# GRU recurrence kernel: gate activations moved into PSUM, update-gate and output accumulators reduced to one bank each, projection and residual work rescheduled

A Trainium2 kernel in raw Bass, reviewed for correctness before it was run.

## The reference

~~~python
import numpy as np
import jax
import jax.numpy as jnp
def _softmax(x, axis=-1):
    return jax.nn.softmax(x, axis=axis)
def _gelu(x):
    return jax.nn.gelu(x, approximate=True)
def _silu(x):
    return jax.nn.silu(x)
def _sigmoid(x):
    return jax.nn.sigmoid(x)
def _layernorm(x, axis=-1, eps=1e-05):
    m = jnp.mean(x, axis=axis, keepdims=True)
    v = jnp.var(x, axis=axis, keepdims=True)
    return (x - m) / jnp.sqrt(v + eps)
def _scatter_add(tgt, idx, src, axis=0):
    return tgt.at[idx].add(src)
def _segment_sum(src, seg, n):
    return jax.ops.segment_sum(src, seg, n)
kernel_name = 'mk_cond_resid_d1_seqx_r4_8652c8'
def setup_inputs(seed: int=0):
    np.random.seed(seed)
    _w = jnp.asarray
    def _rec_inputs():
        import jax
        import jax.numpy as jnp
        _rk = jax.random.key(seed)
        x = 0.0001044 + 1 * jax.random.normal(jax.random.fold_in(_rk, 1), (32, 256, 256), jnp.float32)
        _lenS = 256 - jax.random.randint(jax.random.fold_in(_rk, 7), (32,), 0, max(1, 256 // 4) + 1, jnp.int32)
        _lenS2 = 256 - jax.random.randint(jax.random.fold_in(_rk, 8), (32,), 0, max(1, 256 // 4) + 1, jnp.int32)
        cond_1024 = 0.00141218 + 0.997886 * jax.random.normal(jax.random.fold_in(_rk, 11), (32, 256), jnp.float32)
        return (x, cond_1024)
    x, cond_1024 = _rec_inputs()
    def _L0_cond_setup():
        import jax, jax.numpy as jnp
        import numpy as np
        B, T, C = (64, 128, 256)
        key = jax.random.key(seed)
        ks = jax.random.split(key, 17)
        s_in = 1.0 / np.sqrt(C)
        def lin(kw, kb, fan_in):
            s = 1.0 / np.sqrt(fan_in)
            W = jax.random.uniform(kw, (C, fan_in), jnp.float32, -s, s)
            b = jax.random.uniform(kb, (C,), jnp.float32, -s, s)
            return (W, b)
        Wxz, bxz = lin(ks[0], ks[1], C)
        Whz, bhz = lin(ks[2], ks[3], C)
        Wxr, bxr = lin(ks[4], ks[5], C)
        Whr, bhr = lin(ks[6], ks[7], C)
        Wxh, bxh = lin(ks[8], ks[9], C)
        Whh, bhh = lin(ks[10], ks[11], C)
        Whq, bhq = lin(ks[12], ks[13], C)
        X = jax.random.normal(ks[14], (B, T, C), jnp.float32)
        h0 = jax.random.normal(ks[15], (B, C), jnp.float32)
        return {'X': X, 'h0': h0, 'Wxz': Wxz, 'bxz': bxz, 'Whz': Whz, 'bhz': bhz, 'Wxr': Wxr, 'bxr': bxr, 'Whr': Whr, 'bhr': bhr, 'Wxh': Wxh, 'bxh': bxh, 'Whh': Whh, 'bhh': bhh, 'Whq': Whq, 'bhq': bhq}
    _L0_cond_all = _L0_cond_setup()
    _L0_cond_in = {k: v for k, v in _L0_cond_all.items() if k in ('Wxz', 'bxz', 'Whz', 'bhz', 'Wxr', 'bxr', 'Whr', 'bhr', 'Wxh', 'bxh', 'Whh', 'bhh', 'Whq', 'bhq')}
    del _L0_cond_all
    return {'x': x, 'cond_1024': cond_1024, 'L0_cond_Wxz': _L0_cond_in['Wxz'], 'L0_cond_bxz': _L0_cond_in['bxz'], 'L0_cond_Whz': _L0_cond_in['Whz'], 'L0_cond_bhz': _L0_cond_in['bhz'], 'L0_cond_Wxr': _L0_cond_in['Wxr'], 'L0_cond_bxr': _L0_cond_in['bxr'], 'L0_cond_Whr': _L0_cond_in['Whr'], 'L0_cond_bhr': _L0_cond_in['bhr'], 'L0_cond_Wxh': _L0_cond_in['Wxh'], 'L0_cond_bxh': _L0_cond_in['bxh'], 'L0_cond_Whh': _L0_cond_in['Whh'], 'L0_cond_bhh': _L0_cond_in['bhh'], 'L0_cond_Whq': _L0_cond_in['Whq'], 'L0_cond_bhq': _L0_cond_in['bhq']}
def reference(x, cond_1024, L0_cond_Wxz, L0_cond_bxz, L0_cond_Whz, L0_cond_bhz, L0_cond_Wxr, L0_cond_bxr, L0_cond_Whr, L0_cond_bhr, L0_cond_Wxh, L0_cond_bxh, L0_cond_Whh, L0_cond_bhh, L0_cond_Whq, L0_cond_bhq):
    import jax
    import jax.numpy as jnp
    def _L0_cond_ref(X, h0, Wxz, bxz, Whz, bhz, Wxr, bxr, Whr, bhr, Wxh, bxh, Whh, bhh, Whq, bhq):
        import jax, jax.numpy as jnp
        import numpy as np
        B, T, C = (64, 128, 256)
        Xz = jnp.einsum('btc,hc->tbh', X, Wxz) + bxz
        Xr = jnp.einsum('btc,hc->tbh', X, Wxr) + bxr
        Xh = jnp.einsum('btc,hc->tbh', X, Wxh) + bxh
        def step(H, xs):
            xz, xr, xh = xs
            Z = jax.nn.sigmoid(xz + H @ Whz.T + bhz)
            R = jax.nn.sigmoid(xr + H @ Whr.T + bhr)
            H_tilda = jnp.tanh(xh + R * H @ Whh.T + bhh)
            H_new = Z * H + (1.0 - Z) * H_tilda
            Y = H_new @ Whq.T + bhq
            return (H_new, Y)
        _, Ys = jax.lax.scan(step, h0, (Xz, Xr, Xh))
        return jnp.transpose(Ys, (1, 0, 2))
    x = x + _L0_cond_ref(x, cond_1024, L0_cond_Wxz, L0_cond_bxz, L0_cond_Whz, L0_cond_bhz, L0_cond_Wxr, L0_cond_bxr, L0_cond_Whr, L0_cond_bhr, L0_cond_Wxh, L0_cond_bxh, L0_cond_Whh, L0_cond_bhh, L0_cond_Whq, L0_cond_bhq)
    return x
_drawn_inputs = setup_inputs
def setup_inputs(seed=0):
    import zlib
    import numpy as np
    out = dict(_drawn_inputs(seed))
    spreads = {}
    factors = {'L0_cond_bxz': 21.65,
     'L0_cond_Whz': 3.845,
     'L0_cond_bhz': 23.279,
     'L0_cond_Wxr': 8.0,
     'L0_cond_bxr': 64.0,
     'L0_cond_Whr': 40.972,
     'L0_cond_bhr': 64.0,
     'L0_cond_bxh': 3.155,
     'L0_cond_bhh': 3.53}
    for name, (base, spread) in spreads.items():
        noise = np.random.default_rng([zlib.crc32(name.encode()), seed]).standard_normal(out[name].shape)
        drawn = base * np.exp(spread * noise) if base else spread * noise
        out[name] = jnp.asarray(drawn.astype(out[name].dtype))
    for name, factor in factors.items():
        out[name] = (out[name] * factor).astype(out[name].dtype)
    return out
~~~

## The kernel before

This version passed the check below.

~~~python
import concourse.bass as bass
from concourse import mybir
from contextlib import ExitStack
B = 32
T = 256
C = 256
P = 128
K = C // P
NQ = P // B
CS = 2
NC = T // CS
W = CS * B
SLOTS = 2 * CS
NIT = NC // 2
PAD = 2
DMA = 16
R, N, Z = range(3)
ROUNDS = 24
WCOLS = 192
AHEAD = [((1, 0),)] + [((0, 0), (1, 0), (1, 1))] * (SLOTS - 1)
def gru_kernel(nc, xt, xr, h0t, wx, whz, whr, whh, whq, bxh, bq, out):
    fp32 = mybir.dt.float32
    bf16 = mybir.dt.bfloat16
    ALU = mybir.AluOpType
    ACT = mybir.ActivationFunctionType
    ctx = ExitStack()
    with ctx:
        def sb(name, shape, dt=fp32):
            return ctx.enter_context(nc.sbuf_tensor(name, shape, dt))
        def banks(name, n):
            return ctx.enter_context(nc.psum_tensor(name, [P, n, 512], fp32))
        def sem(name):
            return ctx.enter_context(nc.semaphore(name))
        wx_sb = sb("wx_sb", [P, 3, K, C])
        whz_sb = sb("whz_sb", [P, K, C])
        whr_sb = sb("whr_sb", [P, K, C])
        whh_sb = sb("whh_sb", [P, K, C])
        whq_sb = sb("whq_sb", [P, K, C])
        bxh_sb = sb("bxh_sb", [P, 2, K, 3])
        b_sb = sb("b_sb", [P, K, 3])
        bq_sb = sb("bq_sb", [P, P])
        ones_sb = sb("ones_sb", [P, WCOLS], bf16)
        act_warm = sb("act_warm", [1, 1])
        res_seen = sb("res_seen", [1, 1])
        xt_sb = sb("xt_sb", [P, 2, K, W])
        xres_sb = sb("xres_sb", [P, 2, P])
        o_sb = sb("o_sb", [P, 2, P])
        h_sb = sb("h_sb", [P, K, SLOTS, B])
        r_sb = sb("r_sb", [P, K, B])
        rh_sb = sb("rh_sb", [P, K, B])
        z_sb = sb("z_sb", [P, K, B])
        zh_sb = sb("zh_sb", [P, K, B])
        c_sb = sb("c_sb", [P, K, B])
        u_sb = sb("u_sb", [P, K, B])
        r_ps = banks("r_ps", K)
        c_ps = banks("c_ps", K)
        z_ps = [banks(f"z_ps{p}", 1) for p in range(2)]
        y_ps = [banks(f"y_ps{p}", 1) for p in range(2)]
        s_wx = [sem(f"s_wx{gate}") for gate in (R, N, Z)]
        s_whz = sem("s_whz")
        s_whr = sem("s_whr")
        s_whh = sem("s_whh")
        s_whq = sem("s_whq")
        s_b = sem("s_b")
        s_bq = sem("s_bq")
        s_init = sem("s_init")
        s_xt = [sem(f"s_xt{p}") for p in range(2)]
        s_rows = [sem(f"s_rows{p}") for p in range(2)]
        s_ones = sem("s_ones")
        s_warm = sem("s_warm")
        s_bias = sem("s_bias")
        s_seed0 = sem("s_seed0")
        s_seed_r = sem("s_seed_r")
        s_seed_c = sem("s_seed_c")
        s_seed_z = sem("s_seed_z")
        s_seed_y = sem("s_seed_y")
        s_xt_used = sem("s_xt_used")
        s_r_ps = [sem(f"s_r_ps{o}") for o in range(K)]
        s_z_ps = sem("s_z_ps")
        s_c_ps = [sem(f"s_c_ps{o}") for o in range(K)]
        s_y_ps = sem("s_y_ps")
        s_r = [sem(f"s_r{o}") for o in range(K)]
        s_z = sem("s_z")
        s_c = [sem(f"s_c{o}") for o in range(K)]
        s_rh = [sem(f"s_rh{k}") for k in range(K)]
        s_u = [sem(f"s_u{k}") for k in range(K)]
        s_h = [sem(f"s_h{k}") for k in range(K)]
        s_zh = sem("s_zh")
        s_res = sem("s_res")
        block = ctx.enter_context(nc.Block())
        @block.sync
        def _(sp):
            sp.dma_start(xt_sb[:, 0], xt[PAD]).then_inc(s_xt[0], DMA)
            for gate in (R, N, Z):
                sp.dma_start(wx_sb[:, gate], wx[gate]).then_inc(s_wx[gate], DMA)
            sp.dma_start(xt_sb[:, 1], xt[PAD + 1]).then_inc(s_xt[1], DMA)
            sp.dma_start(bq_sb[:], bq).then_inc(s_bq, DMA)
            sp.dma_start(whq_sb[:], whq).then_inc(s_whq, DMA)
            for p in range(2):
                sp.dma_start(xres_sb[:, p], xr[p]).then_inc(s_rows[p], DMA)
            with sp.Fori(0, NIT) as i:
                for p in range(2):
                    c = i * 2 + p
                    sp.wait_ge(s_xt_used, c + 1)
                    sp.dma_start(xt_sb[:, p], xt[c + 2 + PAD]).then_inc(s_xt[p], DMA)
                    sp.wait_ge(s_res, c * CS + 2 * CS)
                    sp.dma_start(out[c], o_sb[:, p]).then_inc(s_rows[p], DMA)
                    sp.dma_start(xres_sb[:, p], xr[c + PAD]).then_inc(s_rows[p], DMA)
            for p in range(2):
                sp.wait_ge(s_res, (NC + p + 2) * CS)
                sp.dma_start(out[NC + p], o_sb[:, p]).then_inc(s_rows[p], DMA)
            for p in range(2):
                sp.wait_ge(s_xt[p], DMA * (NIT + 1))
                sp.wait_ge(s_rows[p], DMA * 2 * (NIT + 1))
        @block.scalar
        def _(act):
            act.dma_start(bxh_sb[:], bxh).then_inc(s_b, DMA)
            act.dma_start(h_sb[:, :, SLOTS - 1], h0t).then_inc(s_init, DMA)
            act.dma_start(whr_sb[:], whr).then_inc(s_whr, DMA)
            act.dma_start(whz_sb[:], whz).then_inc(s_whz, DMA)
            act.dma_start(whh_sb[:], whh).then_inc(s_whh, DMA)
            act.wait_ge(s_ones, 1)
            nc.scalar.activation(act_warm[:], ones_sb[0:1, 0:1], ACT.Sigmoid)
            def seed(ps, gate):
                return nc.scalar.copy(ps, b_sb[:, :, gate:gate + 1].to_broadcast([P, K, W]))
            def z_view(p):
                return z_ps[p][:, 0, 0:K * W].rearrange("p (o c) -> p o c", o=K)
            def seed_y(p):
                return nc.scalar.copy(y_ps[p][:, 0, 0:P], bq_sb[:])
            act.wait_ge(s_bias, 1)
            act.wait_ge(s_warm, 1)
            seed(r_ps[:, :, 0:W], R).then_inc(s_seed0, 1)
            seed(c_ps[:, :, 0:W], N).then_inc(s_seed0, 1)
            seed(c_ps[:, :, W:2 * W], N).then_inc(s_seed_c, CS)
            seed(z_view(0), Z).then_inc(s_seed0, 1)
            seed(z_view(1), Z).then_inc(s_seed_z, CS)
            act.wait_ge(s_warm, 2)
            act.wait_ge(s_bq, DMA)
            act.wait_ge(s_whq, DMA)
            seed_y(1).then_inc(s_seed_y, CS)
            with act.Fori(0, NIT) as i:
                for u in range(SLOTS):
                    t = i * SLOTS + u
                    p, s = divmod(u, CS)
                    here = slice(B * u, B * u + B)
                    for o in range(K):
                        act.wait_ge(s_r_ps[o], t + 1)
                        nc.scalar.activation(r_sb[:, o], r_ps[:, o, here], ACT.Sigmoid).then_inc(s_r[o], 1)
                    if s == 0:
                        seed(r_ps[:, :, W * (1 - p):W * (1 - p) + W], R).then_inc(s_seed_r, CS)
                    act.wait_ge(s_z_ps, t + 1)
                    nc.scalar.activation(z_sb[:], z_view(p)[:, :, B * s:B * s + B], ACT.Sigmoid).then_inc(s_z, 1)
                    if s == CS - 1:
                        act.wait_ge(s_res, t + CS)
                        seed_y(p).then_inc(s_seed_y, CS)
                    for o in range(K):
                        act.wait_ge(s_c_ps[o], t + 1)
                        nc.scalar.activation(c_sb[:, o], c_ps[:, o, here], ACT.Tanh).then_inc(s_c[o], 1)
                    if s == CS - 1:
                        act.wait_ge(s_xt[p], (i + 2) * DMA)
                        for o in range(K):
                            act.wait_ge(s_c[o], t + 1)
                        seed(c_ps[:, :, W * p:W * p + W], N).then_inc(s_seed_c, CS)
                        seed(z_view(p), Z).then_inc(s_seed_z, CS)
        @block.vector
        def _(dve):
            nc.vector.memset(ones_sb[:], 1.0).then_inc(s_ones, 1)
            dve.wait_ge(s_b, DMA)
            nc.vector.tensor_tensor(b_sb[:], bxh_sb[:, 0], bxh_sb[:, 1], ALU.add).then_inc(s_bias, 1)
            dve.wait_ge(s_init, DMA)
            for k in range(K):
                nc.vector.memset(u_sb[:, k], 0.0).then_inc(s_u[k], 1)
                nc.vector.memset(h_sb[:, k, CS], 0.0).then_inc(s_h[k], 1)
            nc.vector.memset(res_seen[:], 0.0).then_inc(s_res, CS)
            def residual(p, chunk, row_dmas):
                dve.wait_ge(s_rows[p], row_dmas)
                dve.wait_ge(s_y_ps, chunk + PAD + 1)
                nc.vector.tensor_tensor(o_sb[:, p], y_ps[p][:, 0, 0:P], xres_sb[:, p], ALU.add).then_inc(s_res, CS)
            with dve.Fori(0, NIT) as i:
                for u in range(SLOTS):
                    t = i * SLOTS + u
                    p, s = divmod(u, CS)
                    old = h_sb[:, :, (u - 1) % SLOTS]
                    new = h_sb[:, :, u]
                    for k in range(K):
                        dve.wait_ge(s_r[k], t + 1)
                        if u > 0:
                            dve.wait_ge(s_h[k], t + 1)
                        nc.vector.tensor_tensor(rh_sb[:, k], r_sb[:, k], old[:, k], ALU.mult).then_inc(s_rh[k], 1)
                    dve.wait_ge(s_z, t + 1)
                    nc.vector.tensor_tensor(zh_sb[:], z_sb[:], old, ALU.mult).then_inc(s_zh, 1)
                    for k in range(K):
                        dve.wait_ge(s_c[k], t + 1)
                        nc.vector.scalar_tensor_tensor(u_sb[:, k], z_sb[:, k], 1.0, c_sb[:, k],
                                                       ALU.subtract, ALU.mult, reverse0=True).then_inc(s_u[k], 1)
                    dve.wait_ge(s_zh, t + 1)
                    for k in range(K):
                        dve.wait_ge(s_u[k], t + 2)
                        nc.vector.tensor_tensor(new[:, k], zh_sb[:, k], u_sb[:, k], ALU.add).then_inc(s_h[k], 1)
                    if s == 0:
                        residual(p, i * 2 + p - PAD, i * (2 * DMA) + DMA)
            for p in range(2):
                residual(p, NC + p - PAD, NIT * (2 * DMA) + DMA)
        @block.tensor
        def _(pe):
            def mm(ps, weights, moving, start=False, **kw):
                return nc.tensor.matmul(ps, weights, moving, start=start, stop=False, skip_group_check=True, **kw)
            def columns(ps, cols, w, k, o, moving, start=False):
                for j in range(NQ):
                    last = mm(ps[B * j:B * j + B, cols], w[:, k, P * o + B * j:P * o + B * j + B], moving,
                              start=start, tile_position=(0, B * j))
                return last
            def x_piece(p, gate, piece):
                o, k = divmod(piece, K)
                if gate == Z:
                    ps, cols = z_ps[p][:, 0], slice(W * o, W * o + W)
                else:
                    ps, cols = (r_ps if gate == R else c_ps)[:, o], slice(W * p, W * p + W)
                return columns(ps, cols, wx_sb[:, gate], k, o, xt_sb[:, p, k])
            def y_piece(p, k):
                for j in range(NQ):
                    half, step = divmod(j, CS)
                    last = mm(y_ps[p][B * j:B * j + B, 0, 0:P], h_sb[:, k, CS * p + step], whq_sb[:, k, P * half:P * half + P],
                              tile_position=(0, B * j))
                return last
            def r_part(u, k, o, moving):
                return columns(r_ps[:, o], slice(B * u, B * u + B), whr_sb, k, o, moving)
            warm_banks = [ps[:, o] for ps in (r_ps, c_ps) for o in range(K)]
            warm_banks += [ps[p][:, 0] for ps in (z_ps, y_ps) for p in range(2)]
            pe.wait_ge(s_ones, 1)
            for ps in warm_banks:
                warm = mm(ps[:, 0:P], ones_sb[:, 0:P], ones_sb[:, 0:P], start=True)
            warm.then_inc(s_warm, 1)
            spare = y_ps[1][:, 0, 2 * P:2 * P + WCOLS]
            for n in range(ROUNDS):
                for j in range(NQ):
                    warm = mm(spare[B * j:B * j + B], ones_sb[:, B * j:B * j + B], ones_sb[:], start=True,
                              tile_position=(0, B * j))
                if n == ROUNDS - 2:
                    warm.then_inc(s_y_ps, 1)
            warm.then_inc(s_warm, 1)
            pe.wait_ge(s_xt[0], DMA)
            for gate in (R, N, Z):
                pe.wait_ge(s_seed0, gate + 1)
                if gate == N:
                    pe.wait_ge(s_seed_c, CS)
                pe.wait_ge(s_wx[gate], DMA)
                for o in range(K):
                    for k in range(K):
                        ps = z_ps[0][:, 0, W * o:W * o + W] if gate == Z else (r_ps if gate == R else c_ps)[:, o, 0:W]
                        last = mm(ps, wx_sb[:, gate, k, P * o:P * o + P], xt_sb[:, 0, k])
            last.then_inc(s_xt_used, 1)
            pe.wait_ge(s_whr, DMA)
            pe.wait_ge(s_init, DMA)
            for k, o in AHEAD[0]:
                r_part(0, k, o, h_sb[:, k, SLOTS - 1])
            pe.wait_ge(s_whz, DMA)
            pe.wait_ge(s_whh, DMA)
            pe.wait_ge(s_xt[1], DMA)
            with pe.Fori(0, NIT) as i:
                for u in range(SLOTS):
                    t = i * SLOTS + u
                    p, s = divmod(u, CS)
                    q = 1 - p
                    old = h_sb[:, :, (u - 1) % SLOTS]
                    pieces = (2 * s, 2 * s + 1)
                    if u == 0:
                        pe.wait_ge(s_u[1], t + 1)
                        r_part(u, 1, 0, u_sb[:, 1])
                        pe.wait_ge(s_h[0], t + 1)
                        r_part(u, 0, 0, old[:, 0]).then_inc(s_r_ps[0], 1)
                        r_part(u, 0, 1, old[:, 0])
                        pe.wait_ge(s_h[1], t + 1)
                        r_part(u, 1, 1, old[:, 1]).then_inc(s_r_ps[1], 1)
                    else:
                        pe.wait_ge(s_u[0], t + 1)
                        r_part(u, 0, 0, u_sb[:, 0])
                        pe.wait_ge(s_u[1], t + 1)
                        r_part(u, 1, 0, u_sb[:, 1]).then_inc(s_r_ps[0], 1)
                        r_part(u, 1, 1, u_sb[:, 1])
                        pe.wait_ge(s_h[0], t + 1)
                        r_part(u, 0, 1, old[:, 0]).then_inc(s_r_ps[1], 1)
                    if s == 0:
                        pe.wait_ge(s_seed_c, t + 1)
                    x_piece(q, N, pieces[0])
                    if u > 0:
                        pe.wait_ge(s_h[1], t + 1)
                    for o in range(K):
                        for k in range(K):
                            z_mm = columns(z_ps[p][:, 0], slice(W * o + B * s, W * o + B * s + B), whz_sb, k, o, old[:, k])
                    z_mm.then_inc(s_z_ps, 1)
                    x_piece(q, N, pieces[1])
                    if s == 0:
                        pe.wait_ge(s_seed_z, t + 1)
                    x_piece(q, Z, pieces[0])
                    for k in range(K):
                        pe.wait_ge(s_rh[k], t + 1)
                        for o in range(K):
                            c_mm = columns(c_ps[:, o], slice(B * u, B * u + B), whh_sb, k, o, rh_sb[:, k])
                            if k == K - 1:
                                c_mm.then_inc(s_c_ps[o], 1)
                    x_piece(q, Z, pieces[1])
                    if s == 0:
                        pe.wait_ge(s_seed_r, t + 1)
                    for piece in pieces:
                        x_mm = x_piece(q, R, piece)
                    if s == CS - 1:
                        x_mm.then_inc(s_xt_used, 1)
                    pe.wait_ge(s_zh, t + 1)
                    for k, o in AHEAD[(u + 1) % SLOTS]:
                        r_part((u + 1) % SLOTS, k, o, zh_sb[:, k])
                    if s == 0:
                        pe.wait_ge(s_seed_y, t + 1)
                    y_mm = y_piece(q, s)
                    if s == CS - 1:
                        y_mm.then_inc(s_y_ps, 1)
            pe.wait_ge(s_seed_y, T + 1)
            for k in range(K):
                pe.wait_ge(s_h[k], T + 1)
            for k in range(K):
                y_mm = y_piece(1, k)
            y_mm.then_inc(s_y_ps, 1)
def kernel(x, cond_1024, L0_cond_Wxz, L0_cond_bxz, L0_cond_Whz, L0_cond_bhz, L0_cond_Wxr, L0_cond_bxr,
           L0_cond_Whr, L0_cond_bhr, L0_cond_Wxh, L0_cond_bxh, L0_cond_Whh, L0_cond_bhh, L0_cond_Whq,
           L0_cond_bhq):
    import numpy as np
    import concourse.bacc as bacc
    from concourse.bass_utils import run_bass_kernel_spmd
    def contraction_first(w):
        return np.asarray(w).T.reshape(K, P, C).transpose(1, 0, 2)
    x = np.asarray(x)
    def gate_biases(*b):
        return np.stack([np.asarray(v) for v in b]).reshape(3, K, P).transpose(2, 1, 0)
    chunks = x.transpose(2, 1, 0).reshape(K, P, NC, W).transpose(2, 1, 0, 3)
    rows = x.reshape(B, NC, CS, K, P).transpose(1, 3, 2, 0, 4).reshape(NC, P, P)
    arrays = {
        "xt": np.pad(chunks, ((PAD, PAD), (0, 0), (0, 0), (0, 0))),
        "xr": np.pad(rows, ((PAD, 0), (0, 0), (0, 0))),
        "h0t": np.asarray(cond_1024).T.reshape(K, P, B).transpose(1, 0, 2),
        "wx": np.stack([contraction_first(w) for w in (L0_cond_Wxr, L0_cond_Wxh, L0_cond_Wxz)]),
        "whz": contraction_first(L0_cond_Whz),
        "whr": contraction_first(L0_cond_Whr),
        "whh": contraction_first(L0_cond_Whh),
        "whq": contraction_first(L0_cond_Whq),
        "bxh": np.stack([gate_biases(L0_cond_bxr, L0_cond_bxh, L0_cond_bxz),
                         gate_biases(L0_cond_bhr, L0_cond_bhh, L0_cond_bhz)], axis=1),
        "bq": np.repeat(np.asarray(L0_cond_bhq).reshape(K, P), CS * B, axis=0),
    }
    nc = bacc.Bacc("TRN2", target_bir_lowering=False, num_devices=1)
    args, feed = [], {}
    for name, a in arrays.items():
        a = np.ascontiguousarray(a)
        feed[f"in_{name}_dram"] = a
        args.append(nc.dram_tensor(f"in_{name}_dram", a.shape, mybir.dt.from_np(a.dtype),
                                   kind="ExternalInput").ap())
    args.append(nc.dram_tensor("out_dram", (NC + PAD, P, P), mybir.dt.float32, kind="ExternalOutput").ap())
    gru_kernel(nc, *args)
    r = run_bass_kernel_spmd(nc, [feed], core_ids=[0])
    rows = r.results[0]["out_dram"][PAD:]
    return rows.reshape(NC, K, CS, B, P).transpose(3, 0, 2, 1, 4).reshape(B, T, C)
~~~

## The change

The change writes the reset-gate sigmoid and the candidate tanh to a two-bank PSUM tensor, `act_ps`, so that ScalarE writes to its nearer memory and VectorE reads one operand from PSUM. To free those banks, both update-gate chunks share one `z_ps` bank and the output projection uses one `y_ps` bank, with the last chunk's projection held in spare columns of the first `r_ps` bank (`y_end`). The residual add moves to the start of each chunk. The input-projection pieces are redistributed around the recurrent matmuls, with new waits that keep the engines apart on the shared banks.

~~~diff
--- before.py
+++ after.py
@@ -40,23 +40,22 @@
         b_sb = sb("b_sb", [P, K, 3])
         bq_sb = sb("bq_sb", [P, P])
         ones_sb = sb("ones_sb", [P, WCOLS], bf16)
         act_warm = sb("act_warm", [1, 1])
-        res_seen = sb("res_seen", [1, 1])
         xt_sb = sb("xt_sb", [P, 2, K, W])
         xres_sb = sb("xres_sb", [P, 2, P])
         o_sb = sb("o_sb", [P, 2, P])
         h_sb = sb("h_sb", [P, K, SLOTS, B])
-        r_sb = sb("r_sb", [P, K, B])
         rh_sb = sb("rh_sb", [P, K, B])
         z_sb = sb("z_sb", [P, K, B])
         zh_sb = sb("zh_sb", [P, K, B])
-        c_sb = sb("c_sb", [P, K, B])
         u_sb = sb("u_sb", [P, K, B])
         r_ps = banks("r_ps", K)
         c_ps = banks("c_ps", K)
-        z_ps = [banks(f"z_ps{p}", 1) for p in range(2)]
-        y_ps = [banks(f"y_ps{p}", 1) for p in range(2)]
+        z_ps = banks("z_ps", 1)
+        y_ps = banks("y_ps", 1)
+        act_ps = banks("act_ps", K)
+        y_end = r_ps[:, 0, CS * W:CS * W + P]
         s_wx = [sem(f"s_wx{gate}") for gate in (R, N, Z)]
         s_whz = sem("s_whz")
         s_whr = sem("s_whr")
         s_whh = sem("s_whh")
@@ -76,8 +75,9 @@
         s_seed_y = sem("s_seed_y")
         s_xt_used = sem("s_xt_used")
         s_r_ps = [sem(f"s_r_ps{o}") for o in range(K)]
         s_z_ps = sem("s_z_ps")
+        s_xz_ps = sem("s_xz_ps")
         s_c_ps = [sem(f"s_c_ps{o}") for o in range(K)]
         s_y_ps = sem("s_y_ps")
         s_r = [sem(f"s_r{o}") for o in range(K)]
         s_z = sem("s_z")
@@ -102,13 +102,13 @@
                 for p in range(2):
                     c = i * 2 + p
                     sp.wait_ge(s_xt_used, c + 1)
                     sp.dma_start(xt_sb[:, p], xt[c + 2 + PAD]).then_inc(s_xt[p], DMA)
-                    sp.wait_ge(s_res, c * CS + 2 * CS)
+                    sp.wait_ge(s_res, c * CS + CS)
                     sp.dma_start(out[c], o_sb[:, p]).then_inc(s_rows[p], DMA)
                     sp.dma_start(xres_sb[:, p], xr[c + PAD]).then_inc(s_rows[p], DMA)
             for p in range(2):
-                sp.wait_ge(s_res, (NC + p + 2) * CS)
+                sp.wait_ge(s_res, (NC + p + 1) * CS)
                 sp.dma_start(out[NC + p], o_sb[:, p]).then_inc(s_rows[p], DMA)
             for p in range(2):
                 sp.wait_ge(s_xt[p], DMA * (NIT + 1))
                 sp.wait_ge(s_rows[p], DMA * 2 * (NIT + 1))
@@ -123,11 +123,9 @@
             nc.scalar.activation(act_warm[:], ones_sb[0:1, 0:1], ACT.Sigmoid)
             def seed(ps, gate):
                 return nc.scalar.copy(ps, b_sb[:, :, gate:gate + 1].to_broadcast([P, K, W]))
             def z_view(p):
-                return z_ps[p][:, 0, 0:K * W].rearrange("p (o c) -> p o c", o=K)
-            def seed_y(p):
-                return nc.scalar.copy(y_ps[p][:, 0, 0:P], bq_sb[:])
+                return z_ps[:, 0, K * W * p:K * W * p + K * W].rearrange("p (o c) -> p o c", o=K)
             act.wait_ge(s_bias, 1)
             act.wait_ge(s_warm, 1)
             seed(r_ps[:, :, 0:W], R).then_inc(s_seed0, 1)
             seed(c_ps[:, :, 0:W], N).then_inc(s_seed0, 1)
@@ -135,33 +133,34 @@
             seed(z_view(0), Z).then_inc(s_seed0, 1)
             seed(z_view(1), Z).then_inc(s_seed_z, CS)
             act.wait_ge(s_warm, 2)
             act.wait_ge(s_bq, DMA)
+            nc.scalar.copy(y_end, bq_sb[:]).then_inc(s_seed0, 1)
             act.wait_ge(s_whq, DMA)
-            seed_y(1).then_inc(s_seed_y, CS)
             with act.Fori(0, NIT) as i:
                 for u in range(SLOTS):
                     t = i * SLOTS + u
                     p, s = divmod(u, CS)
                     here = slice(B * u, B * u + B)
                     for o in range(K):
                         act.wait_ge(s_r_ps[o], t + 1)
-                        nc.scalar.activation(r_sb[:, o], r_ps[:, o, here], ACT.Sigmoid).then_inc(s_r[o], 1)
+                        nc.scalar.activation(act_ps[:, o, 0:B], r_ps[:, o, here], ACT.Sigmoid).then_inc(s_r[o], 1)
                     if s == 0:
                         seed(r_ps[:, :, W * (1 - p):W * (1 - p) + W], R).then_inc(s_seed_r, CS)
                     act.wait_ge(s_z_ps, t + 1)
                     nc.scalar.activation(z_sb[:], z_view(p)[:, :, B * s:B * s + B], ACT.Sigmoid).then_inc(s_z, 1)
-                    if s == CS - 1:
+                    if s == 0:
                         act.wait_ge(s_res, t + CS)
-                        seed_y(p).then_inc(s_seed_y, CS)
+                        nc.scalar.copy(y_ps[:, 0, 0:P], bq_sb[:]).then_inc(s_seed_y, CS)
                     for o in range(K):
                         act.wait_ge(s_c_ps[o], t + 1)
-                        nc.scalar.activation(c_sb[:, o], c_ps[:, o, here], ACT.Tanh).then_inc(s_c[o], 1)
+                        nc.scalar.activation(act_ps[:, o, B:2 * B], c_ps[:, o, here], ACT.Tanh).then_inc(s_c[o], 1)
                     if s == CS - 1:
                         act.wait_ge(s_xt[p], (i + 2) * DMA)
                         for o in range(K):
                             act.wait_ge(s_c[o], t + 1)
                         seed(c_ps[:, :, W * p:W * p + W], N).then_inc(s_seed_c, CS)
+                        act.wait_ge(s_xz_ps, t + 1)
                         seed(z_view(p), Z).then_inc(s_seed_z, CS)
         @block.vector
         def _(dve):
             nc.vector.memset(ones_sb[:], 1.0).then_inc(s_ones, 1)
@@ -170,38 +169,37 @@
             dve.wait_ge(s_init, DMA)
             for k in range(K):
                 nc.vector.memset(u_sb[:, k], 0.0).then_inc(s_u[k], 1)
                 nc.vector.memset(h_sb[:, k, CS], 0.0).then_inc(s_h[k], 1)
-            nc.vector.memset(res_seen[:], 0.0).then_inc(s_res, CS)
-            def residual(p, chunk, row_dmas):
+            def residual(ps, p, chunk, row_dmas):
                 dve.wait_ge(s_rows[p], row_dmas)
                 dve.wait_ge(s_y_ps, chunk + PAD + 1)
-                nc.vector.tensor_tensor(o_sb[:, p], y_ps[p][:, 0, 0:P], xres_sb[:, p], ALU.add).then_inc(s_res, CS)
+                nc.vector.tensor_tensor(o_sb[:, p], ps, xres_sb[:, p], ALU.add).then_inc(s_res, CS)
             with dve.Fori(0, NIT) as i:
                 for u in range(SLOTS):
                     t = i * SLOTS + u
                     p, s = divmod(u, CS)
                     old = h_sb[:, :, (u - 1) % SLOTS]
                     new = h_sb[:, :, u]
+                    if s == 0:
+                        residual(y_ps[:, 0, 0:P], p, i * 2 + p - PAD, i * (2 * DMA) + DMA)
                     for k in range(K):
                         dve.wait_ge(s_r[k], t + 1)
                         if u > 0:
                             dve.wait_ge(s_h[k], t + 1)
-                        nc.vector.tensor_tensor(rh_sb[:, k], r_sb[:, k], old[:, k], ALU.mult).then_inc(s_rh[k], 1)
+                        nc.vector.tensor_tensor(rh_sb[:, k], act_ps[:, k, 0:B], old[:, k], ALU.mult).then_inc(s_rh[k], 1)
                     dve.wait_ge(s_z, t + 1)
                     nc.vector.tensor_tensor(zh_sb[:], z_sb[:], old, ALU.mult).then_inc(s_zh, 1)
                     for k in range(K):
                         dve.wait_ge(s_c[k], t + 1)
-                        nc.vector.scalar_tensor_tensor(u_sb[:, k], z_sb[:, k], 1.0, c_sb[:, k],
+                        nc.vector.scalar_tensor_tensor(u_sb[:, k], z_sb[:, k], 1.0, act_ps[:, k, B:2 * B],
                                                        ALU.subtract, ALU.mult, reverse0=True).then_inc(s_u[k], 1)
                     dve.wait_ge(s_zh, t + 1)
                     for k in range(K):
                         dve.wait_ge(s_u[k], t + 2)
                         nc.vector.tensor_tensor(new[:, k], zh_sb[:, k], u_sb[:, k], ALU.add).then_inc(s_h[k], 1)
-                    if s == 0:
-                        residual(p, i * 2 + p - PAD, i * (2 * DMA) + DMA)
-            for p in range(2):
-                residual(p, NC + p - PAD, NIT * (2 * DMA) + DMA)
+            for p, ps in enumerate((y_ps[:, 0, 0:P], y_end)):
+                residual(ps, p, NC + p - PAD, NIT * (2 * DMA) + DMA)
         @block.tensor
         def _(pe):
             def mm(ps, weights, moving, start=False, **kw):
                 return nc.tensor.matmul(ps, weights, moving, start=start, stop=False, skip_group_check=True, **kw)
@@ -212,27 +210,27 @@
                 return last
             def x_piece(p, gate, piece):
                 o, k = divmod(piece, K)
                 if gate == Z:
-                    ps, cols = z_ps[p][:, 0], slice(W * o, W * o + W)
+                    ps, cols = z_ps[:, 0], slice(K * W * p + W * o, K * W * p + W * o + W)
                 else:
                     ps, cols = (r_ps if gate == R else c_ps)[:, o], slice(W * p, W * p + W)
                 return columns(ps, cols, wx_sb[:, gate], k, o, xt_sb[:, p, k])
-            def y_piece(p, k):
+            def y_piece(ps, p, k):
                 for j in range(NQ):
                     half, step = divmod(j, CS)
-                    last = mm(y_ps[p][B * j:B * j + B, 0, 0:P], h_sb[:, k, CS * p + step], whq_sb[:, k, P * half:P * half + P],
+                    last = mm(ps[B * j:B * j + B], h_sb[:, k, CS * p + step], whq_sb[:, k, P * half:P * half + P],
                               tile_position=(0, B * j))
                 return last
             def r_part(u, k, o, moving):
                 return columns(r_ps[:, o], slice(B * u, B * u + B), whr_sb, k, o, moving)
-            warm_banks = [ps[:, o] for ps in (r_ps, c_ps) for o in range(K)]
-            warm_banks += [ps[p][:, 0] for ps in (z_ps, y_ps) for p in range(2)]
             pe.wait_ge(s_ones, 1)
-            for ps in warm_banks:
-                warm = mm(ps[:, 0:P], ones_sb[:, 0:P], ones_sb[:, 0:P], start=True)
+            for ps in (r_ps[:, 0], r_ps[:, 1], c_ps[:, 0], c_ps[:, 1], z_ps[:, 0], y_ps[:, 0]):
+                mm(ps[:, 0:P], ones_sb[:, 0:P], ones_sb[:, 0:P], start=True)
+            for ps in (z_ps[:, 0], r_ps[:, 0]):
+                warm = mm(ps[:, P:2 * P], ones_sb[:, 0:P], ones_sb[:, 0:P])
             warm.then_inc(s_warm, 1)
-            spare = y_ps[1][:, 0, 2 * P:2 * P + WCOLS]
+            spare = act_ps[:, 0, 0:WCOLS]
             for n in range(ROUNDS):
                 for j in range(NQ):
                     warm = mm(spare[B * j:B * j + B], ones_sb[:, B * j:B * j + B], ones_sb[:], start=True,
                               tile_position=(0, B * j))
@@ -243,12 +241,14 @@
             for gate in (R, N, Z):
                 pe.wait_ge(s_seed0, gate + 1)
                 if gate == N:
                     pe.wait_ge(s_seed_c, CS)
+                if gate == Z:
+                    pe.wait_ge(s_seed_z, CS)
                 pe.wait_ge(s_wx[gate], DMA)
                 for o in range(K):
                     for k in range(K):
-                        ps = z_ps[0][:, 0, W * o:W * o + W] if gate == Z else (r_ps if gate == R else c_ps)[:, o, 0:W]
+                        ps = z_ps[:, 0, W * o:W * o + W] if gate == Z else (r_ps if gate == R else c_ps)[:, o, 0:W]
                         last = mm(ps, wx_sb[:, gate, k, P * o:P * o + P], xt_sb[:, 0, k])
             last.then_inc(s_xt_used, 1)
             pe.wait_ge(s_whr, DMA)
             pe.wait_ge(s_init, DMA)
@@ -281,45 +281,50 @@
                         pe.wait_ge(s_h[0], t + 1)
                         r_part(u, 0, 1, old[:, 0]).then_inc(s_r_ps[1], 1)
                     if s == 0:
                         pe.wait_ge(s_seed_c, t + 1)
-                    x_piece(q, N, pieces[0])
+                    x_piece(q, N, 3 * s)
                     if u > 0:
                         pe.wait_ge(s_h[1], t + 1)
+                    if s == 0:
+                        pe.wait_ge(s_seed_z, t + 1)
                     for o in range(K):
                         for k in range(K):
-                            z_mm = columns(z_ps[p][:, 0], slice(W * o + B * s, W * o + B * s + B), whz_sb, k, o, old[:, k])
+                            first_col = K * W * p + W * o + B * s
+                            z_mm = columns(z_ps[:, 0], slice(first_col, first_col + B), whz_sb, k, o, old[:, k])
                     z_mm.then_inc(s_z_ps, 1)
-                    x_piece(q, N, pieces[1])
-                    if s == 0:
-                        pe.wait_ge(s_seed_z, t + 1)
-                    x_piece(q, Z, pieces[0])
+                    if s == 0:
+                        x_piece(q, N, 1)
+                        x_piece(q, N, 2)
+                    else:
+                        pe.wait_ge(s_seed_y, t + 1)
+                        y_piece(y_ps[:, 0, 0:P], q, 0)
                     for k in range(K):
                         pe.wait_ge(s_rh[k], t + 1)
                         for o in range(K):
                             c_mm = columns(c_ps[:, o], slice(B * u, B * u + B), whh_sb, k, o, rh_sb[:, k])
                             if k == K - 1:
                                 c_mm.then_inc(s_c_ps[o], 1)
-                    x_piece(q, Z, pieces[1])
+                    pe.wait_ge(s_z, t + 1)
+                    for piece in pieces:
+                        xz_mm = x_piece(q, Z, piece)
                     if s == 0:
                         pe.wait_ge(s_seed_r, t + 1)
-                    for piece in pieces:
-                        x_mm = x_piece(q, R, piece)
-                    if s == CS - 1:
-                        x_mm.then_inc(s_xt_used, 1)
+                        for piece in range(3):
+                            x_piece(q, R, piece)
+                    else:
+                        xz_mm.then_inc(s_xz_ps, CS)
+                        x_piece(q, R, 3).then_inc(s_xt_used, 1)
                     pe.wait_ge(s_zh, t + 1)
                     for k, o in AHEAD[(u + 1) % SLOTS]:
                         r_part((u + 1) % SLOTS, k, o, zh_sb[:, k])
-                    if s == 0:
-                        pe.wait_ge(s_seed_y, t + 1)
-                    y_mm = y_piece(q, s)
                     if s == CS - 1:
-                        y_mm.then_inc(s_y_ps, 1)
-            pe.wait_ge(s_seed_y, T + 1)
+                        y_piece(y_ps[:, 0, 0:P], q, 1).then_inc(s_y_ps, 1)
+            pe.wait_ge(s_seed0, 4)
             for k in range(K):
                 pe.wait_ge(s_h[k], T + 1)
             for k in range(K):
-                y_mm = y_piece(1, k)
+                y_mm = y_piece(y_end, 1, k)
             y_mm.then_inc(s_y_ps, 1)
 def kernel(x, cond_1024, L0_cond_Wxz, L0_cond_bxz, L0_cond_Whz, L0_cond_bhz, L0_cond_Wxr, L0_cond_bxr,
            L0_cond_Whr, L0_cond_bhr, L0_cond_Wxh, L0_cond_bxh, L0_cond_Whh, L0_cond_bhh, L0_cond_Whq,
            L0_cond_bhq):
~~~

## The check

The check is the build for the chip, then a run in the instruction-level simulator with its race detector on. The run must end, and the outputs must be finite and agree with the reference within bounds. The ways it can end:

A. it passes
B. a data race: two accesses to the same memory (SBUF, PSUM or DRAM) that nothing orders, a PSUM bank conflict among them
C. a semaphore race: a wait that different increments can meet, or an increment or clear that is not ordered with a wait and can change what the wait sees
D. deadlock or hang: instructions wait on each other for ever, whether the build finds the cycle, the simulator stops, or the run times out
E. NaN or inf turns up in an output or on the way
F. wrong values: finite, but they differ from the reference by more than the check allows
G. a read of memory that was never written or still holds another tile's data, or an access out of bounds
H. the build refuses the kernel: no space, an operand or instruction that the hardware rules do not allow, or a check of the builder such as low-precision accumulation
I. the chip stops the program with an error

## The review, before the run

**Space.** `r_ps` 2, `c_ps` 2, `z_ps` 1, `y_ps` 1 and `act_ps` 2 make exactly 8 banks. No VectorE op takes two PSUM inputs.

**Written bits.** `start=True` on columns 0:128 clears each warmed bank's bits. The extra matmul on `P:2*P` of `z_ps` and `r_ps[:, 0]` then overwrites and sets the rest. The later `start=True` rounds touch only `act_ps`. Seeds therefore accumulate correctly, `y_end` included.

**`act_ps`.**
- ACT writes bank 1 while DVE reads bank 0.
- Tanh follows `s_c_ps[0]`, which PE raises only after both `s_rh` waits, so the sigmoid reads are over.
- The next sigmoid follows `s_r_ps[0]`, which comes after `s_u[1]`, so the tanh reads are over.
- The warm-up rounds end before `s_warm` reaches 2, and ACT waits for that.

**`z_ps`, now one bank.**
- Before `z_mm`, PE needs `s_seed_z >= 2c+1`. The seeds give 2 + 2c.
- X pieces follow `pe.wait_ge(s_z, t + 1)`.
- The reseed follows `s_xz_ps >= 2c+2`, which is what `CS` per chunk gives.
- The prologue gained `if gate == Z: pe.wait_ge(s_seed_z, CS)`. Safe.

**`y_ps`.**
- Residual c waits for `s_y_ps >= c+1` (one warm increment plus one per chunk).
- ACT's seed waits for `s_res >= 2c+2`, which is that same residual.
- PE waits for `s_seed_y >= 2c+2`. No cycle.
- The tail needs `s_y_ps` 129 and 130, and `s_res` 258 and 260. All are reached.

**`c_ps`.** Pieces 0, 1, 2 run in the first step and 3 in the second. Piece 3 writes bank 1 after `s_u[1]`, so the earlier tanh read is done.

**DMA buffers.** All twelve x pieces precede `x_piece(q, R, 3).then_inc(s_xt_used, 1)`. The `s_rows` waits still count every increment, `i*32+16`. `s_whq` still reaches PE through ACT's seed.

**`h_sb`.** Slots 2 and 3 are initialised before the first `y_piece`. Each slot is rewritten only after a tanh that depends on PE having passed the projection.

**`r_ps` inside the loop.** ACT reads bank 0 while PE finishes bank 1. X pieces wait for `s_seed_r` in the first step, and in the second they follow `s_rh`. Safe.

**`r_ps` bank 0 in the prologue: least trust.** `y_end = r_ps[:, 0, CS * W:CS * W + P]` is columns 128:256 of the bank whose columns 0:128 hold the reset-gate accumulators. ACT fills it here:

`act.wait_ge(s_warm, 2)`, `act.wait_ge(s_bq, DMA)`, `nc.scalar.copy(y_end, bq_sb[:]).then_inc(s_seed0, 1)`

That raises `s_seed0` to 4. PE's gate R loop waits only for `s_seed0 >= 1`, `s_xt[0]` and `s_wx[R]`, then writes `r_ps[:, 0, 0:W]`. The pre-loop `r_part(0, 1, 0, ...)` waits for `s_whr` and `s_init`. The first step's `r_part` calls wait for VectorE memsets and loads.

None of these is ordered with the copy in either direction. PE first asks for `s_seed0` 4 after the whole loop. The first later link, ACT's first `s_r`, comes after these matmuls.

The columns are disjoint, but the bank and all four quadrants are the same. The Trainium skill's "PSUM — Partial Sum Buffer" page says two engines there at once collide whatever the columns, so ordering must go by bank.

Overlap is also likely in time. If the loads land during the 96 warm-up matmuls, `s_warm` 2 releases ACT's copy just as PE starts gate R. If they land later, `bq` is queued directly behind `xt[PAD + 1]`, whose arrival is one of the last gates on the loop's first bank-0 matmuls.

The same hazard is guarded elsewhere: gate N waits for `s_seed_c` and gate Z for `s_seed_z`, both covering other columns of the same bank. Gate R has no matching wait for `y_end`. Making PE wait for `s_seed0` 4 there would need the copy issued before the other seeds or a semaphore of its own.

**Numerics.** The same fp32 formulas as before.

Chances: A 13%, B 79%, C 1%, D 2%, E 1%, F 2%, G 1%, H 1%, I 0%.

Forecast: B

## The result

The version failed with a data race.

~~~text
PsumBankConflict: PSUM bank conflict (core 0): Activation WRITE(r_ps) and the earlier PE WRITE(r_ps) both use PSUM bank 0, partitions 0-31, and nothing orders them: the earlier instruction is PE instruction #106 and engine Activation is only synchronized with PE instructions through #104. Two engines may not access one 2048-byte PSUM bank within the same 32-partition quadrant at the same time, reads included and whether or not their bytes overlap (here partitions 0-127 on PE and 0-127 on Activation): the bank is one single-ported RAM per partition and the hardware does not arbitrate. On trn2 the NEFF runs to completion and NRT reports TRAINIUM_NC_ERROR_TYPE_PSUM_COLLISION (NRT_EXEC_COMPLETED_WITH_ERR, code 1004), a colliding read can return corrupted data and a colliding Activation or DVE write is mostly dropped; measured for every pairing of a PE write, an Activation read or write and a DVE read or write in one block, clean across quadrants and across banks. Order the two with a semaphore wait, or put them on different banks. (neuron-cc's scheduler fences such pairs, in a pass concourse does not run; Tile serializes the accesses to each PSUM bank.)
Prior Instruction I-457 :  PE Matmult out=[dt.float32@r_ps_set:[[1024, 128], [1, 64]]] in=[dt.float32@xt_sb_set+64:[[256, 128], [1, 64]], dt.float32@wx_sb_set+256:[[1536, 128], [1, 128]]] start_tensor_calc=False stop_tensor_calc=False tile_size=(128, 128) tile_position=(0, 0) 
Current Instruction I-148 : ACT TensorCopy wait:S[s_bq]>=16 out=[dt.float32@r_ps_set+128:[[1024, 128], [1, 128]]] in=[dt.float32@bq_sb_set:[[128, 128], [1, 128]]]  update:S[s_seed0]++1
~~~

## The repair

A later version passed the same check. Against the failing version:

~~~diff
--- before.py
+++ after.py
@@ -54,7 +54,7 @@
         z_ps = banks("z_ps", 1)
         y_ps = banks("y_ps", 1)
         act_ps = banks("act_ps", K)
-        y_end = r_ps[:, 0, CS * W:CS * W + P]
+        y_end = act_ps[:, 0, CS * B:CS * B + P]
         s_wx = [sem(f"s_wx{gate}") for gate in (R, N, Z)]
         s_whz = sem("s_whz")
         s_whr = sem("s_whr")
@@ -226,10 +226,10 @@
             pe.wait_ge(s_ones, 1)
             for ps in (r_ps[:, 0], r_ps[:, 1], c_ps[:, 0], c_ps[:, 1], z_ps[:, 0], y_ps[:, 0]):
                 mm(ps[:, 0:P], ones_sb[:, 0:P], ones_sb[:, 0:P], start=True)
-            for ps in (z_ps[:, 0], r_ps[:, 0]):
-                warm = mm(ps[:, P:2 * P], ones_sb[:, 0:P], ones_sb[:, 0:P])
+            mm(z_ps[:, 0, P:2 * P], ones_sb[:, 0:P], ones_sb[:, 0:P])
+            warm = mm(y_end, ones_sb[:, 0:P], ones_sb[:, 0:P], start=True)
             warm.then_inc(s_warm, 1)
-            spare = act_ps[:, 0, 0:WCOLS]
+            spare = act_ps[:, 1, 0:WCOLS]
             for n in range(ROUNDS):
                 for j in range(NQ):
                     warm = mm(spare[B * j:B * j + B], ones_sb[:, B * j:B * j + B], ones_sb[:], start=True,
~~~

## Which parts matter

Each of these was run through the same check:

- only the part of the repair at lines 57 to 57 (from `y_end = r_ps[:, 0, CS * W:CS * W + P]`) of the failing version: passed the check
- only the part of the repair at lines 229 to 232 (from `for ps in (z_ps[:, 0], r_ps[:, 0]):`) of the failing version: failed with a data race, as before

## Why

The fault begins at `y_end = r_ps[:, 0, CS * W:CS * W + P]`. With CS 2, W 64 and P 128, that is columns 128 to 255 of the first `r_ps` bank. Columns 0 to 127 of the same bank hold the reset-gate accumulators for half `o` = 0. The bytes are disjoint, but the bank and all four partition quadrants are shared.

ScalarE fills `y_end` with `nc.scalar.copy(y_end, bq_sb[:]).then_inc(s_seed0, 1)`, after waiting for `s_warm` 2 and `s_bq`. The copy is the fourth increment of `s_seed0`. For gate R, PE waits only for `s_seed0` 1, `s_xt[0]` and `s_wx[R]`, then writes `r_ps[:, 0, 0:W]`. Until the first step's `s_rh` wait, nothing makes PE wait for the copy. Nothing makes the copy wait for PE's gate matmuls.

The numbers in the message fit this. Before the gate loop PE issues 6 + 2 warm matmuls and then 24 rounds of 4, which is 8 + 96 = 104. The last of them carries the second `s_warm` increment, so ACT is "only synchronized with PE instructions through #104". Then #105 is gate R with `o` = 0, `k` = 0, and #106 is `o` = 0, `k` = 1. The printed operands agree: output at offset 0 of `r_ps`, `xt_sb_set+64` for `k` = 1, and `wx_sb_set+256` for gate 0, `k` = 1. The reported ACT instruction writes `r_ps_set+128`, which is `y_end`.

The repair that counts is `y_end = act_ps[:, 0, CS * B:CS * B + P]`, columns 64 to 191 of the first `act_ps` bank. That part alone passed. In that bank:

- The warm rounds come before the copy through `s_warm` 2.
- ScalarE's later sigmoid and tanh writes follow the copy on the same engine.
- VectorE reads the bank only after `s_r` or `s_c`, which ACT raises after the copy.
- PE returns to the bank only in the tail, after `s_seed0` 4 and `s_h` T + 1.

No PE access to that bank is left unordered with the copy, so this cures the fault rather than hiding it.

The part at the warm matmuls and `spare`, run alone, failed with the race as before, so it has no share in removing it. Its effect with the moved `y_end` is on the written bits. One `start=True` matmul sets them on `y_end`, and the rounds move to `act_ps` bank 1.

With the first part alone those bits come from the rounds themselves. `spare = act_ps[:, 0, 0:WCOLS]` covers columns 0 to 191, and CS * B + P is also 192. Used alone, the second part would also put a `start=True` on the `r_ps` bank after its columns 0:128 were warmed. By the Trainium skill's "PSUM — Partial Sum Buffer" page that clears the bits there, so the first reset-gate seeds in that bank would be overwritten. That run was reported as a data race, so no values from it are shown.

The evidence does not settle whether the two accesses overlap in time. Only one pair is reported. The pre-loop `r_part(0, k, o, ...)` call and the first step's bank-0 matmuls before its `s_rh` wait are equally unordered by the code, but no message names them.

## On a chip

It could do harm on a chip: the tool's message and the Trainium skill's "PSUM — Partial Sum Buffer" page both say a PE write meeting a ScalarE write in one bank and quadrant raises status 1004 and mostly drops the ScalarE write, here the bias seed of the last output chunk. It happens only if the accesses coincide, which depends on when the `bq` load and the loads PE waits for land, and nothing shown measures that.

## The review in hindsight

The review named the fault and its letter. The deciding step was to treat `y_end` as an access to the whole first `r_ps` bank and then set the copy's `s_seed0` value of 4 against the gate R wait for 1. Comparing with gates N and Z, whose waits cover the other columns of their banks, made the missing one visible.

One remark was wrong: "Making PE wait for `s_seed0` 4 there would need the copy issued before the other seeds or a semaphore of its own." Beyond what the earlier seeds already need, the copy needs only `s_warm` 2, which PE raises before gate R, and the `bq` load, which waits for nothing. All four increments come from ACT in program order, so the value 4 implies the first three seeds as well. A plain `pe.wait_ge(s_seed0, 4)` before gate R would therefore order the pair without deadlock, at the price of PE waiting for `bq` (not run). The review quoted the copy's two waits, but did not follow through that neither depends on gate R.

## What to carry to other kernels

When a change packs another tensor into spare columns of a PSUM bank, list every engine that touches that bank and quadrant and find a semaphore for each pair, disjoint columns included. Look hardest at the prologue: a seed write released by a late load can be unordered with matmuls that wait only for earlier seeds. A bank where one engine's later writes already follow the seed, and where PE returns only at the end, can be a better home, but every other access to it has to be checked in the same way. When moving an accumulator, also check which `start=True` matmul last cleared the bits of its new bank and whether its columns are set again.
